# A change to a kernel

A Trainium2 kernel in raw Bass. Each change is traced through the code before it is run; then its result is given, and at the end why.

## The inputs

From the reference program:

~~~python
kernel_name = 'mk_prb_d1_jaxref_r8_855086'
_drawn_inputs = setup_inputs
def setup_inputs(seed: int=0):
    np.random.seed(seed)
    _w = jnp.asarray
    def _L0_attn_setup():
        import jax, jax.numpy as jnp
        import numpy as np
        DIM = 128
        NUM_HEADS = 16
        key = jax.random.key(seed)
        k_x, k_qw, k_qb, k_pw, k_pb = jax.random.split(key, 5)
        x = jax.random.normal(k_x, (2, 256, DIM), dtype=jnp.float32)
        s = 1.0 / np.sqrt(DIM)
        qkv_w = jax.random.uniform(k_qw, (3 * DIM, DIM), minval=-s, maxval=s, dtype=jnp.float32)
        qkv_b = jax.random.uniform(k_qb, (3 * DIM,), minval=-s, maxval=s, dtype=jnp.float32)
        proj_w = jax.random.uniform(k_pw, (DIM, DIM), minval=-s, maxval=s, dtype=jnp.float32)
        proj_b = jax.random.uniform(k_pb, (DIM,), minval=-s, maxval=s, dtype=jnp.float32)
        return {'x': x, 'qkv_w': qkv_w, 'qkv_b': qkv_b, 'proj_w': proj_w, 'proj_b': proj_b}
    _L0_attn_in = _L0_attn_setup()
    def _L0_ffn_setup():
        import jax, jax.numpy as jnp
        import numpy as np
        B, T, D, H, E, TOPK = (2, 256, 128, 512, 8, 2)
        def sq_relu(x):
            return jnp.square(jax.nn.relu(x))
        key = jax.random.key(seed)
        ks = jax.random.split(key, 6)
        s = 0.02
        return {'x': jax.random.normal(ks[0], (B, T, D), dtype=jnp.float32), 'W_router': jax.random.normal(ks[1], (D, E), dtype=jnp.float32) * s, 'W_up': jax.random.normal(ks[2], (E, D, H), dtype=jnp.float32) * s, 'W_down': jax.random.normal(ks[3], (E, H, D), dtype=jnp.float32) * s, 'W_sh_up': jax.random.normal(ks[4], (D, H), dtype=jnp.float32) * s, 'W_sh_down': jax.random.normal(ks[5], (H, D), dtype=jnp.float32) * s}
    _L0_ffn_in = _L0_ffn_setup()
    _d = {'L0_attn_x': _L0_attn_in['x'], 'L0_attn_qkv_w': _L0_attn_in['qkv_w'], 'L0_attn_qkv_b': _L0_attn_in['qkv_b'], 'L0_attn_proj_w': _L0_attn_in['proj_w'], 'L0_attn_proj_b': _L0_attn_in['proj_b'], 'L0_ffn_W_router': _L0_ffn_in['W_router'], 'L0_ffn_W_up': _L0_ffn_in['W_up'], 'L0_ffn_W_down': _L0_ffn_in['W_down'], 'L0_ffn_W_sh_up': _L0_ffn_in['W_sh_up'], 'L0_ffn_W_sh_down': _L0_ffn_in['W_sh_down']}
    _x0 = _d['L0_attn_x']
    _d['L0_attn_x'] = jax.random.normal(jax.random.fold_in(jax.random.key(seed), 1), (16, 256, 128), dtype=_x0.dtype)
    del _x0
    return _d
def setup_inputs(seed=0):
    import zlib
    import numpy as np
    out = dict(_drawn_inputs(seed))
    spreads = {}
    factors = {'L0_ffn_W_router': 3.229, 'L0_ffn_W_up': 3.105, 'L0_ffn_W_down': 2.84}
    for name, (base, spread) in spreads.items():
        noise = np.random.default_rng([zlib.crc32(name.encode()), seed]).standard_normal(out[name].shape)
        drawn = base * np.exp(spread * noise) if base else spread * noise
        out[name] = jnp.asarray(drawn.astype(out[name].dtype))
    for name, factor in factors.items():
        out[name] = (out[name] * factor).astype(out[name].dtype)
    return out
~~~

## The kernel

This version passes the check below. Parts that the changes do not touch are left out, as marked.

~~~python
from contextlib import ExitStack
import concourse.bass as bass
from concourse import mybir
F32 = mybir.dt.float32
F32R = mybir.dt.float32r
I32 = mybir.dt.int32
ALU = mybir.AluOpType
ACT = mybir.ActivationFunctionType
AX_X = mybir.AxisListType.X
P = 128
B, T, D = 16, 256, 128
NH, HD = 16, 8
QUADS, LANES = 4, 4
TT = T // P
TILES = B * TT
E, H = 8, 512
# ... lines 17 to 21 left out
VW = 32
ONE = 2 * HD
CHUNK = 4
CHUNKS = TILES // CHUNK
# ... lines 26 to 32 left out
ROUTED_AT = 8
TURN = {(-2, 3): 1, (-2, 5): 2, (-1, 0): 3, (-1, 2): 4, (-1, 4): 5, (-1, 6): 6, (-1, 7): 7}
ROUTE = {(-2, 2): 0, (-1, 1): 1, (-1, 3): 2, (-1, 4): 3, (-1, 5): 4, (-1, 7): 5, (0, 0): 6, (0, 1): 7}
# ... lines 36 to 41 left out
WIDE = 256
FILL = {(-2, 3): 22, (-1, 0): 16}
def build(nc, x, wqkvT, bqkv, wprojT, bproj, w_router, w_up, w_down, w_sup, w_sdown, slots, results, out):
    with ExitStack() as ctx:
        def sb(name, shape, dt=F32):
            return ctx.enter_context(nc.sbuf_tensor(name, shape, dt))
        def bank(name, n=1):
            return ctx.enter_context(nc.psum_tensor(name, [P, 512 * n], F32))
        def sem(name):
            return ctx.enter_context(nc.semaphore(name))
        X = sb("X", [P, TILES, D])
        xT_hi = sb("xT_hi", [P, B * T], F32R)
        xT_lo = sb("xT_lo", [P, B * T], F32R)
        up_hi = sb("up_hi", [P, H], F32R)
        up_lo = sb("up_lo", [P, H], F32R)
        block_w = sb("block_w", [P, 4, H])
        block_hi = sb("block_hi", [P, 2, H], F32R)
        block_lo = sb("block_lo", [P, 2, H], F32R)
        block_relu = sb("block_relu", [P, 2, 2 * T])
        down_w = sb("down_w", [P, FFNS, HC, D])
        w_hi = sb("w_hi", [P, E + 3 * D], F32R)
        w_lo = sb("w_lo", [P, E + 3 * D], F32R)
        wv_hi, wv_lo = (w[:, E:E + D] for w in (w_hi, w_lo))
# ... lines 65 to 67 left out
        ident = sb("ident", [P, P])
        bias = sb("bias", [P, 2])
        bias_rows = sb("bias_rows", [P, 2 * D])
# ... lines 71 to 84 left out
        gathered = sb("gathered", [P, 2, 2 * TT, D])
        resid = sb("resid", [P, 2, TT * D])
        early = sb("early", [P, EARLY, TT * D])
        later = sb("later", [P, 2, TILES * E])
        same = sb("same", [P, E])
        part_hi = sb("part_hi", [P, 2, 2, T], F32R)
        part_lo = sb("part_lo", [P, 2, 2, T], F32R)
        q_bands = sb("q_bands", [P, BANDS, QUADS, T], F32R)
        k_bands = sb("k_bands", [P, BANDS, QUADS, T], F32R)
        v_ones = sb("v_ones", [P, 2, TT, NH * VW])
        probs = sb("probs", [P, 4, 1024])
        maxes = sb("maxes", [P, 2, TT, LANES, 2])
        max_rows = sb("max_rows", [8, 2, T], F32R)
        out_raw = sb("out_raw", [P, 2, T])
        recips = sb("recips", [P, 2, 2 * TT * LANES])
        attn = sb("attn", [P, TT, D])
# ... lines 101 to 106 stand in the diff
        wst = gathered[:, 1].rearrange("p a d -> p (a d)")[:, 0:3 * D]
        xs = [a.rearrange("p (k d) -> p k d", d=D)[:, 2 * k:2 * k + 2]
# ... lines 109 to 114 stand in the diff
            w = TILES * E
            return down_w[:, LATE:].rearrange("p e c d -> p (e c d)")[:, k * w:k * w + w].rearrange("p (t e) -> p t e", e=E)
        sbank = bank("sbank", 2)
        tbank = bank("tbank", 2)
        obank = bank("obank")
        pbank = bank("pbank")
        wbank = bank("wbank")
        fbank = bank("fbank")
# ... lines 123 to 135 left out
        v_ones_set = sem("v_ones_set")
# ... lines 137 to 140 left out
        bias_in_bank = sem("bias_in_bank")
        bias_ready = sem("bias_ready")
# ... lines 143 to 147 left out
        wqk_split = sem("wqk_split")
        pooled_ready = sem("pooled_ready")
        chunk_turned = sem("chunk_turned")
# ... lines 151 to 156 stand in the diff
        same_ready = sem("same_ready")
        later_ready = sem("later_ready")
        tile_sums_done = sem("tile_sums_done")
# ... lines 160 to 179 left out
        resid_loaded = [sem("resid_loaded0"), sem("resid_loaded1")]
        resid_biased = sem("resid_biased")
        qk_projected = sem("qk_projected")
# ... lines 183 to 189 stand in the diff
        relu_ready = sem("relu_ready")
        hidden0_ready = sem("hidden0_ready")
        hidden1_ready = sem("hidden1_ready")
# ... lines 193 to 198 left out
        values_done = sem("values_done")
# ... lines 200 to 208 left out
        def wait(eng, s, n):
            if n > 0:
                eng.wait_ge(s, n)
# ... lines 212 to 233 left out
        def _(sp):
            xv = x.rearrange("b (t p) d -> p (b t) d", p=P)
            ov = out.rearrange("b (t p) d -> p (b t) d", p=P)
            def tokens(k, t0, t1):
                sp.dma_start(X[:, t0:t1, :], xv[:, t0:t1, :]).then_inc(tokens_loaded[k], 16)
            tokens(0, 0, 4)
            for k, (dst, src) in enumerate(((wst[:], wqkvT), (rows[0:1, 0:384], bqkv), (rows[0:1, 384:512], bproj),
                                            (wrouter[:], w_router))):
                sp.dma_start(dst, src).then_inc(weights_loaded[k], 16)
            tokens(1, 4, 12)
            tokens(2, 12, 20)
            sp.dma_start(rawsh, w_sup).then_inc(shared_up_loaded, 16)
            tokens(3, 20, 26)
            tokens(4, 26, 32)
            sp.dma_start(down_w[:, 0], w_sdown.rearrange("(c p) d -> p c d", p=P)).then_inc(shared_down_loaded, 16)
            rows_of = wprojT.rearrange("(n g q d) c -> n q g d c", n=2, g=2, q=LANES)
            for n in range(2):
                for q in range(LANES):
                    for g in range(2):
                        to = 64 * n + 16 * q + HD * g
                        sp.dma_start(wproj[to:to + HD], rows_of[n, q, g]).then_inc(weights_loaded[4], 16)
            sp.wait_ge(bands_set, 2)
            def residual(b):
                sp.dma_start(resid[:, b % 2, :].rearrange("p (t d) -> p t d", t=TT),
                             xv[:, b * TT:b * TT + TT, :]).then_inc(resid_loaded[b % 2], 16)
            def place(c, dst, src, part):
                sp.dma_start(dst[part::4, c % BANDS, :, :].bitcast(F32), src.bitcast(F32)).then_inc(bands_placed[c % 2], 16)
            def bands(c):
                r = c % 2
                sp.wait_ge(qk_hi_ready, c + 1)
                if c == 1:
                    sp.wait_ge(slots_zeroed, 32)
                wait(sp, scores_T_done, (c - BANDS + 1) * SLOTS)
# ... lines 267 to 270 left out
                sp.wait_ge(qk_lo_ready, c + 1)
                place(c, q_bands, part_lo[:, r, 0, :], 1)
                place(c, k_bands, part_lo[:, r, 1, :], 2)
            def maxima(c, n):
                sp.wait_ge(max_rows_ready, 2 * c + n + 1)
                sp.dma_start(q_bands[TOP::32, c % BANDS, 2 * n:2 * n + 2, :].bitcast(F32),
                             max_rows[:, n, :].bitcast(F32)).then_inc(maxes_placed[n], 16)
            def store(c):
                sp.wait_ge(batch_final, c + 1)
                sp.dma_start(ov[:, c * TT:c * TT + TT, :], X[:, c * TT:c * TT + TT, :]).then_inc(stored, 16)
            def body(b):
# ... lines 282 to 285 left out
                if has_maxima(b):
                    maxima(b + 1, 0)
                    wait(sp, batch_added, b)
# ... lines 289 to 298 left out
            def routed():
                sp.wait_ge(scattered[0], 16 * TILES)
                sp.wait_ge(scattered[1], 16 * TILES)
                def load(q, slot):
                    rows_ = slots[bass.ds(q * 2 * P, 2 * P), :].rearrange("(k p) d -> p k d", p=P)
                    sp.dma_start(xs[slot], rows_).then_inc(pair_loaded[slot], 16)
                def load_next(q, slot):
                    sp.wait_ge(pair_turned, q + 1)
                    load(q + 4, slot)
                    sp.wait_ge(block_lo_ready, q + 1)
                    load_w(q + 4, slot)
                def store_result(q, r):
                    sp.wait_ge(result_ready, q + 1)
                    rows_ = results[bass.ds(q * 2 * P, 2 * P), :].rearrange("(k p) d -> p k d", p=P)
                    sp.dma_start(rows_, ys[:, 2 * r:2 * r + 2, :]).then_inc(result_stored[r], 16)
                for q in range(4):
                    if q == 2:
                        sp.wait_ge(batch_projected, ROUTED_AT)
# ... lines 317 to 320 left out
                with sp.Fori(0, rounds) as i:
# ... lines 322 to 329 left out
            for b in ITERATIONS:
                body(b)
                if b in (1, 2, 4, 5):
                    if b == 4:
                        sp.wait_ge(block_expert_ready, 3)
# ... lines 335 to 340 stand in the diff
                    routed()
            for c in range(len(FINAL), B):
                store(c)
            sp.wait_ge(stored, 16 * B)
        @block.gpsimd
        def _(pool):
            nc.gpsimd.memset(ident[:], 0.0).then_inc(ident_ready, 1)
            pool.wait_ge(ident_ready, 1)
            nc.gpsimd.affine_select(out=ident[:], in_=ident[:], compare_op=ALU.not_equal, fill=1.0, base=0,
                                    pattern=[[-1, P]], channel_multiplier=1).then_inc(ident_ready, 1)
            nc.gpsimd.memset(k_bands[:].bitcast(F32), 1.0).then_inc(bands_set, 1)
            nc.gpsimd.memset(v_ones[:], 0.0).then_inc(v_ones_set, 1)
            pool.wait_ge(v_ones_set, 1)
            nc.gpsimd.memset(v_ones[:].rearrange("p r t (h c) -> p (r t h) c", c=VW)[:, :, ONE:ONE + 1], 1.0).then_inc(v_ones_set, 1)
            def selectors():
                nc.gpsimd.memset(sel, 1.0).then_inc(selectors_ready, 1)
                pool.wait_ge(selectors_ready, 1)
                nc.gpsimd.affine_select(out=sel[:, 0, :], in_=sel[:, 0, :], compare_op=ALU.is_gt, fill=0.0, base=0,
# ... lines 359 to 363 left out
            def add_bias(b):
                pool.wait_ge(resid_loaded[b % 2], 16 * (b // 2 + 1))
                x2 = resid[:, b % 2, :].rearrange("p (t d) -> p t d", t=TT)
                nc.gpsimd.tensor_tensor(x2, x2, bias_rows[:, D:].unsqueeze(1).to_broadcast([P, TT, D]),
                                        ALU.add).then_inc(resid_biased, 1)
# ... lines 369 to 392 left out
            for h in range(2):
                nc.gpsimd.tensor_copy(later[:, h, 0:TILES * E].rearrange("p (t e) -> p t e", e=E),
                                      same[:].unsqueeze(1).to_broadcast([P, TILES, E])).then_inc(later_ready, 1)
                pool.wait_ge(later_ready, 2 * h + 1)
                nc.gpsimd.affine_select(out=later[:, h, 0:TILES * E], in_=later[:, h, 0:TILES * E], compare_op=ALU.is_gt, fill=0.0,
                                        base=-P * h, pattern=[[1, TILES * E]], channel_multiplier=-1).then_inc(later_ready, 1)
# ... lines 399 to 401 left out
            for c in range(CHUNKS - POOLED, CHUNKS):
                for t in range(CHUNK * c, CHUNK * c + CHUNK):
# ... lines 404 to 410 stand in the diff
                    add_bias(b)
                if b == FIRST[0]:
                    pool.wait_ge(places_ready, 2)
                    pool.wait_ge(slots_zeroed, 32)
                if b == ROUTED_AT + 1:
# ... lines 416 to 421 stand in the diff
                        if FIRST <= (b, j) < (ROUTED_AT + 1, 0) and sent < 2 * TILES:
                            if k == 0:
# ... lines 424 to 426 left out
                    if b > ROUTED_AT:
# ... lines 428 to 430 left out
            for n in range(fetched, 4 * B):
                collect(n)
        @block.scalar
        def _(act):
            def high_part(c):
                act.wait_ge(chunk_turned, c + 1)
                nc.scalar.activation(xT_hi[:, 512 * c:512 * c + 512], t_half[c % 2], ACT.Copy).then_inc(xT_hi_ready, 1)
# ... lines 438 to 440 left out
            def standardise(c):
                for t in range(CHUNK * c, CHUNK * c + CHUNK):
                    ins = nc.scalar.activation(X[:, t, :], X[:, t, :], ACT.Identity, bias=norms[:, 2, t:t + 1],
                                               scale=norms[:, 1, t:t + 1])
                ins.then_inc(scaled_ready, 1)
            def prepare(c):
# ... lines 447 to 451 left out
                if c == 3:
                    roots(3, 3 * CHUNK, TILES)
# ... lines 454 to 457 left out
            roots(1, 0, CHUNK)
            high_part(0)
            act.wait_ge(bias_ready, 1)
            def after(b):
                if b == -2:
                    act.wait_ge(bands_set, 2)
                    some, all_ = 2 * QUADS * T, NT * D
                    src = q_bands[:, 1:3].rearrange("p c g t -> p (c g t)").bitcast(F32)
                    dst = slots.rearrange("(p t) d -> p (t d)", p=P)
                    act.dma_start(dst[:, 0:4 * some].rearrange("p (n w) -> p n w", w=some),
                                  src.unsqueeze(1).to_broadcast([P, 4, some])).then_inc(slots_zeroed, 16)
# ... lines 469 to 483 stand in the diff
                for qk in range(2):
                    ins = nc.scalar.activation(part_hi[:, c % 2, qk, :], pbank[:, qk * T:qk * T + T], ACT.Identity,
                                               bias=bias[:, qk:qk + 1])
                ins.then_inc(qk_hi_ready, 1)
            def keep_output(c, n):
                act.wait_ge(values_done, c * QUADS + 2 * n + 2)
                wait(act, out_turned, 2 * (c - 1) + n + 1)
                nc.scalar.activation(out_raw[:, n], obank[:, n * T:n * T + T], ACT.Copy).then_inc(out_kept, 1)
            def keep_maxima(c, n):
                act.wait_ge(maxes_turned, 2 * c + n + 1)
                wait(act, maxes_placed[n], 16 * c)
                a = T * (1 - n)
                nc.scalar.activation(max_rows[:, n, :], wbank[0:8, a:a + T], ACT.Copy).then_inc(max_rows_ready, 1)
            def keep_attn_T(c, with_maxima):
# ... lines 498 to 500 left out
                wait(act, batch_projected, c)
                nc.scalar.activation(attn_T[:], wbank[:, 0:T], ACT.Copy).then_inc(attn_T_ready, 1)
            def relu(c, n):
                act.wait_ge(up_done, 2 * c + n + 1)
                if n == 0:
                    wait(act, hidden1_ready, c)
                else:
                    act.wait_ge(hidden0_ready, c + 1)
                nc.scalar.activation(relu_T[:], fbank[:], ACT.Relu).then_inc(relu_ready, 1)
            def square(c):
                act.wait_ge(relu_ready, 2 * c + 1)
                wait(act, batch_projected, c)
                nc.scalar.activation(hidden_T[:, 0:2, :].rearrange("p c m -> p (c m)"), relu_T[:], ACT.Square).then_inc(hidden0_ready, 1)
            def body(b):
                F, A, N, Q = has_end(b), has_values(b), has_maxima(b), has_projections(b)
                for j in range(SLOTS):
                    if A:
                        act.wait_ge(scores_T_done, b * SLOTS + j + 1)
                        wait(act, values_done, b * QUADS + j // 2 - 1)
                        nc.scalar.activation(probs[:, j % 4, :], tbank[:], ACT.Exp, scale=SCALE).then_inc(exps_ready, 1)
# ... lines 521 to 533 left out
                    if j == 4 and F:
                        keep_attn_T(b - 1, N)
                    if j == 4 and N:
# ... lines 537 to 542 stand in the diff
                    act.wait_ge(s, n)
            def step(p, i, c):
                if has(p + 1):
                    act.wait_ge(block_w_loaded[(c + 1) % 4], i * 16 + ((c + 1) // 4 + 1) * 16)
                    wait_any(block_up_done, p * 2)
                    nc.scalar.activation(block_hi[:, (c + 1) % 2, :], block_w[:, (c + 1) % 4, :], ACT.Copy).then_inc(block_hi_ready, 1)
                if has(p):
                    for k in range(2):
                        act.wait_ge(block_up_done, p * 2 + (k + 1))
                        wait_any(block_squared, p * 2 + (k - 1))
                        nc.scalar.activation(block_relu[:, k, :], (t_half, (wbank[:], fbank[:]))[c % 2][k], ACT.Relu).then_inc(block_relu_ready, 1)
                if has(p + 1):
                    act.wait_ge(pair_turned, p + 2)
                    nc.scalar.activation(pair_hi[:].rearrange("p k d -> p (k d)"), s_half[0][:, 0:2 * P],
                                         ACT.Copy).then_inc(pair_hi_ready, 1)
                if has(p - 1):
# ... lines 559 to 561 left out
                    nc.scalar.activation(ys[:, 2 * r:2 * r + 2, :].rearrange("p k d -> p (k d)"), pbank[:, 0:2 * D],
                                         ACT.Copy).then_inc(result_ready, 1)
            for b in ITERATIONS:
# ... lines 565 to 570 stand in the diff
            chain = [0]
            def link(ins):
                chain[0] += 1
                ins.then_inc(dve_link, 1)
                dve.wait_ge(dve_link, chain[0])
            def statistics(t0, t1):
# ... lines 577 to 584 left out
                nc.vector.tensor_scalar(norms[:, 0, t0:t1], mean_var[:, t0:t1, 1], EPS, None, ALU.add).then_inc(variances_ready, 1)
# ... lines 586 to 601 left out
            def low_part(c):
                dve.wait_ge(xT_hi_ready, c + 1)
                cols = slice(512 * c, 512 * c + 512)
# ... lines 605 to 639 left out
            nc.vector.tensor_copy(bias_rows[:], wbank[:, 128:384]).then_inc(bias_ready, 1)
# ... lines 641 to 644 left out
            nc.vector.tensor_tensor(w_lo[:, 0:E], wrouter[:], w_hi[:, 0:E].bitcast(F32), ALU.subtract).then_inc(wrouter_split, 1)
            dve.wait_ge(ident_ready, 2)
            nc.vector.tensor_reduce(same[:], ident[:].rearrange("p (k e) -> p e k", e=E), AX_X, ALU.add).then_inc(same_ready, 1)
            dve.wait_ge(tokens_loaded[1], 16)
            statistics(CHUNK, 3 * CHUNK)
            Xf = X[:].rearrange("p t d -> p (t d)")
            def bc(ap):
                return ap.unsqueeze(2).to_broadcast([P, TILES, E])
            ends = tile_counts[:, 3, :]
            def choose(j):
                p, work, rest = table(0), table(3), table(4)
                wt = rank[:].unsqueeze(1).to_broadcast([P, TILES, E])
# ... lines 657 to 660 left out
                def first(k):
                    link(nc.vector.tensor_reduce(chosen_rows[:, 2, :], work, AX_X, ALU.max))
                    link(nc.vector.tensor_tensor(table(1 + k), work, bc(chosen_rows[:, 2, :]), ALU.is_equal))
# ... lines 664 to 670 stand in the diff
                if j == 2:
                    best(0, p)
                if j == 3:
                    first(0)
                if j == 4:
                    link(nc.vector.tensor_scalar(rest, table(1), -2.0, None, ALU.mult))
                    link(nc.vector.tensor_tensor(rest, rest, p, ALU.add))
                if j == 5:
                    best(1, rest)
                if j == 6:
                    first(1)
                    nc.vector.tensor_tensor(table(5), table(1), table(2), ALU.add).then_inc(chosen_ready, 1)
                if j == 7:
                    link(nc.vector.tensor_tensor(chosen_rows[:, 2, :], chosen_rows[:, 0, :], chosen_rows[:, 1, :], ALU.add))
                    link(nc.vector.tensor_scalar(chosen_rows[:, 2, :], chosen_rows[:, 2, :], 1e-6, None, ALU.add))
# ... lines 686 to 688 left out
            def place(j):
# ... lines 690 to 711 left out
                if j == 4:
# ... lines 713 to 717 left out
                    nc.vector.tensor_scalar(block_down[:], block_expert[:], 1.0, float(H), ALU.add, ALU.mult).then_inc(block_expert_ready, 1)
                    nc.vector.tensor_scalar(block_up[:], block_expert[:], float(P), None, ALU.mult).then_inc(block_expert_ready, 1)
            def low_qk(c):
                dve.wait_ge(qk_hi_ready, c + 1)
                for qk in range(2):
                    ins = nc.vector.scalar_tensor_tensor(
                        out=part_lo[:, c % 2, qk, :], in0=pbank[:, qk * T:qk * T + T], scalar=bias[:, qk:qk + 1],
                        in1=part_hi[:, c % 2, qk, :].bitcast(F32), op0=ALU.add, op1=ALU.subtract)
                ins.then_inc(qk_lo_ready, 1)
            def row_maxima(c, j):
                g, pair = j // 2, j % 2
                dve.wait_ge(scores_done, c * SLOTS + j + 1)
                wait(dve, maxes_turned, 2 * (c - 1) + g // 2 + 1)
                nc.vector.tensor_reduce(maxes[:, g // 2, :, 2 * pair:2 * pair + 2, g % 2].rearrange("p t q -> p q t"),
                                        sbank[:].rearrange("p (q t k) -> p q t k", q=2, t=TT), AX_X, ALU.max,
                                        negate=True).then_inc(maxes_ready, 1)
            def hidden1(c):
                dve.wait_ge(relu_ready, 2 * c + 2)
# ... lines 736 to 748 stand in the diff
                m = wbank[:, 0:TT * P].rearrange("p (t q c) -> p t q c", t=TT, q=LANES)
                nc.vector.reciprocal(recips[:, n, :].rearrange("p (t q g) -> p t q g", t=TT, q=LANES), m[:, :, :, ONE::HD]).then_inc(recips_ready, 1)
                dve.wait_ge(recips_ready, 2 * c + n + 1)
                for t in range(TT):
                    ins = nc.vector.tensor_tensor(
                        attn[:, t, 64 * n:64 * n + 64].rearrange("p (q g d) -> p q g d", q=LANES, g=2),
                        m[:, t, :, 0:ONE].rearrange("p q (g d) -> p q g d", g=2),
                        recips[:, n, :].rearrange("p (t q g) -> p t q g", t=TT, q=LANES)[:, t].unsqueeze(3).to_broadcast([P, LANES, 2, HD]),
                        ALU.mult)
                ins.then_inc(attn_ready, 1)
            def add_batch(c):
# ... lines 760 to 763 left out
                nc.vector.tensor_tensor(early[:, c, :] if c < EARLY else Xf[:, c * TT * D:(c + 1) * TT * D], fbank[:, 0:T], resid[:, c % 2, :],
                                        ALU.add).then_inc(batch_added, 1)
            def first_expert(c):
                dve.wait_ge(batch_added, c + 1)
                dve.wait_ge(rows_gathered[c % 2], (c // 2 + 1) * 64)
                for t in range(TT):
                    o = X[:, c * TT + t, :]
                    nc.vector.scalar_tensor_tensor(out=o, in0=gathered[:, c % 2, t, :], scalar=chosen_rows[:, 0, c * TT + t:c * TT + t + 1],
                                                   in1=early[:, c, t * D:t * D + D] if c < EARLY else o, op0=ALU.mult, op1=ALU.add).then_inc(first_expert_added, 1)
            def second_expert(c):
                dve.wait_ge(first_expert_added, (c + 1) * TT)
# ... lines 775 to 779 left out
            def body(b):
                F, A, N, Q = has_end(b), has_values(b), has_maxima(b), has_projections(b)
                for j in range(SLOTS):
                    if (b, j) in TURN:
                        prepare(TURN[b, j])
                    for k in CHOOSE.get((b, j), ()):
# ... lines 786 to 788 left out
                    if N:
# ... lines 790 to 794 left out
                    if j == 2 and Q:
                        low_qk(b + 2)
                    if j == 3 and F:
# ... lines 798 to 805 stand in the diff
                        add_batch(b - 1)
            def wait_any(s, n):
                if not isinstance(n, int) or n > 0:
                    dve.wait_ge(s, n)
            def step(p, i, c):
                if has(p + 1):
                    dve.wait_ge(block_hi_ready, p + 2)
                    nc.vector.tensor_tensor(block_lo[:, (c + 1) % 2, :], block_w[:, (c + 1) % 4, :],
                                            block_hi[:, (c + 1) % 2, :].bitcast(F32), ALU.subtract).then_inc(block_lo_ready, 1)
                if has(p):
                    for k in range(2):
# ... lines 817 to 819 left out
                        nc.vector.tensor_tensor(hr[:, c % 2, 2 * k:2 * k + 2, :].rearrange("p c m -> p (c m)"), block_relu[:, k, :],
                                                block_relu[:, k, :], ALU.mult).then_inc(block_squared, 1)
# ... lines 822 to 836 left out
        def _(pe):
            def three(o, lh, ll, rh, rl):
                nc.tensor.matmul(o, lh, rl, start=True, stop=False)
                nc.tensor.matmul(o, ll, rh, start=False, stop=False)
                return nc.tensor.matmul(o, lh, rh, start=False, stop=True)
            def transposed(c):
                if c == 0:
                    pe.wait_ge(tokens_ready, 1)
                elif c < CHUNKS - POOLED:
                    pe.wait_ge(scaled_ready, c)
                else:
                    pe.wait_ge(pooled_ready, c + 1 - (CHUNKS - POOLED))
                wait(pe, xT_lo_ready, c - 1)
                for t in range(CHUNK):
                    ins = nc.tensor.transpose(t_half[c % 2][:, t * P:t * P + P], X[:, CHUNK * c + t, :], ident[:])
                ins.then_inc(chunk_turned, 1)
# ... lines 853 to 865 stand in the diff
            for qk in range(2):
                a = 1024 + D * qk
                nc.tensor.matmul(wbank[:, qk:qk + 1], rows[0:1, a:a + D], rows[0:1, 512:513], start=True, stop=True)
            nc.tensor.matmul(wbank[:, 128:384], rows[0:1, 512:640], rows[0:1, 256:512],
                             start=True, stop=True).then_inc(bias_in_bank, 1)
            fill(6)
            transposed(0)
            fill(7)
            pe.wait_ge(wqk_split, 1)
            chosen = table(5).rearrange("p t e -> p (t e)")
            def sum_tiles():
                pe.wait_ge(chosen_ready, 1)
                pe.wait_ge(selectors_ready, 4)
                for h in range(2):
                    ins = nc.tensor.matmul(fbank[:, h * P:h * P + P], chosen[:, h * P:h * P + P], sel[:, 1, :], start=True, stop=True)
                ins.then_inc(tile_sums_done, 1)
            def count():
                pe.wait_ge(tile_sums_kept, 1)
                pe.wait_ge(later_ready, 4)
                n = TILES * E
                nc.tensor.matmul(fbank[:, 0:n], sel[:, 0, :], chosen, start=True, stop=False)
                for h in range(2):
                    nc.tensor.matmul(fbank[:, 0:n], tile_sums[:, h, :], later[:, h, 0:n], start=False, stop=h == 1)
                for h in range(2):
                    ins = nc.tensor.matmul(fbank[:, n:n + E], tile_sums[:, h, :], same[:], start=h == 0, stop=h == 1)
                ins.then_inc(counted, 1)
            def tokens_T(c):
                cols = slice(c * T, c * T + T)
# ... lines 894 to 913 stand in the diff
                    if c == 0:
                        pe.wait_ge(counts_kept, 1)
                else:
                    pe.wait_ge(relu_ready, 2 * c + 1)
                for k in range(2):
                    w = slice((2 * n + k) * P, (2 * n + k + 1) * P)
                    ins = three(fbank[:, k * T:k * T + T], up_hi[:, w], up_lo[:, w], *tokens_T(c))
                ins.then_inc(up_done, 1)
            def down_and_project(c, t):
                pe.wait_ge(hidden0_ready, c + 1)
                pe.wait_ge(hidden1_ready, c + 1)
                o, s = fbank[:, t * D:t * D + D], slice(t * P, t * P + P)
# ... lines 926 to 929 left out
                if t == TT - 1:
                    ins.then_inc(batch_projected, 1)
            def turn(c, n):
                pe.wait_ge(out_kept, 2 * c + n + 1)
                for t in range(TT):
                    ins = nc.tensor.transpose(wbank[:, t * P:t * P + P], out_raw[:, n, t * P:t * P + P], ident[:])
                ins.then_inc(out_turned, 1)
            def turn_maxima(c, n):
                pe.wait_ge(maxes_ready, c * SLOTS + 4 * n + 4)
                for t in range(TT):
                    a = T * (1 - n) + t * P
                    ins = nc.tensor.transpose(wbank[0:8, a:a + P], maxes[:, n, t].rearrange("p q g -> p (q g)"), ident[:])
                ins.then_inc(maxes_turned, 1)
            def turn_attn(c):
                pe.wait_ge(attn_ready, 2 * c + 2)
                for t in range(TT):
                    ins = nc.tensor.transpose(wbank[:, t * P:t * P + P], attn[:, t, :], ident[:])
                ins.then_inc(attn_turned, 1)
            def values(c, g):
# ... lines 949 to 954 stand in the diff
                for kt in range(TT):
                    for q in range(LANES):
                        e = probs[:, (2 * g + 1 - q // 2) % 4, (2 * (q % 2) + kt) * T:(2 * (q % 2) + kt + 1) * T]
                        at, n = (4 * g + q) * VW - HD * (g % 2), g // 2
                        ins = nc.tensor.matmul(obank[32 * q:32 * q + 32, n * T:n * T + T], v_ones[:, c % 2, kt, at:at + VW], e,
                                               start=kt == 0 and g % 2 == 0, stop=kt == 1 and g % 2 == 1)
                ins.then_inc(values_done, 1)
            def scores(b, j):
                N, A = has_maxima(b), has_values(b)
                g, pair = j // 2, j % 2
                r, r1 = b % BANDS, (b + 1) % BANDS
                if N:
                    if j == 0:
                        pe.wait_ge(bands_placed[(b + 1) % 2], 96 * ((b + 1) // 2 + 1))
                    wait(pe, maxes_ready, (b + 1) * SLOTS + j)
                if A:
# ... lines 971 to 974 left out
                    wait(pe, exps_ready, b * SLOTS + j)
# ... lines 976 to 991 left out
            def body(b):
                F, A, N, Q = has_end(b), has_values(b), has_maxima(b), has_projections(b)
                for j in range(SLOTS):
                    if b == -1 and j == 0:
                        pe.wait_ge(v_ones_set, 2)
                        pe.wait_ge(weights_loaded[4], 16 * NH)
# ... lines 998 to 1001 left out
                    if j == 0:
                        if A:
                            wait(pe, attn_ready, 2 * b - 1)
# ... lines 1005 to 1024 left out
                            turn(b - 1, 1)
                        if A:
                            values(b, 0)
# ... lines 1028 to 1035 stand in the diff
                        if N:
                            if b == 0:
                                pe.wait_ge(max_rows_ready, 2)
# ... lines 1039 to 1043 left out
                    if j == 6 and A:
                        if F:
                            pe.wait_ge(attn_T_ready, b)
                        if N:
                            pe.wait_ge(max_rows_ready, 2 * b + 3)
                        turn(b, 0)
                        values(b, 2)
                    if j == 7 and F:
                        down_and_project(b - 1, 1)
                    fill(FILL.get((b, j), 0))
                    if (b, j) in TURN:
                        transposed(TURN[b, j])
                    if (b, j) in ROUTE:
                        route(ROUTE[b, j])
            def wait_any(s, n):
                if not isinstance(n, int) or n > 0:
# ... lines 1060 to 1062 left out
            def step(p, i, c):
                if has(p):
# ... lines 1065 to 1068 left out
                    for m in range(HC):
                        o = (t_half, (wbank[:], fbank[:]))[c % 2][m // 2][:, m % 2 * T:m % 2 * T + T]
                        w = slice(m * P, m * P + P)
                        ins = three(o, block_hi[:, c % 2, w], block_lo[:, c % 2, w], xh, xl)
                        if m % 2:
                            ins.then_inc(block_up_done, 1)
                if has(p + 1):
                    pe.wait_ge(pair_loaded[(c + 1) % 4], i * 16 + ((c + 1) // 4 + 1) * 16)
                    for k in range(2):
                        ins = nc.tensor.transpose(s_half[0][:, k * P:k * P + P], xs[(c + 1) % 4][:, k, :], ident[:])
                    ins.then_inc(pair_turned, 1)
                if has(p - 1):
# ... lines 1081 to 1083 left out
                    for k in range(2):
                        for m in range(HC):
                            ins = nc.tensor.matmul(pbank[:, k * D:k * D + D], hr[:, (c - 1) % 2, m, k * P:k * P + P],
                                                   Dnf[:, bass.ds(at + m * D, D)], start=m == 0, stop=m == HC - 1)
                    ins.then_inc(pair_down_done, 1)
                if has(p + 1):
                    pe.reg_load(experts[(c - 1) % 2], block_down[0:1, bass.ds(p + 1, 1)])
            def routed():
# ... lines 1092 to 1098 stand in the diff
                pe.wait_ge(block_expert_ready, 2)
                pe.wait_ge(down_loaded, 16 * E)
                steps(step, pe)
                pe.wait_ge(result_ready, PAIRS)
            for b in ITERATIONS:
                body(b)
                if b == -1:
                    pe.wait_ge(xT_lo_ready, CHUNKS)
                if b == ROUTED_AT:
# ... lines 1108 to 1127 left out
~~~

## The check

Each version is built for the chip and then run in the instruction-level simulator with its race detector on. The run must end, and the outputs must be finite and agree with the reference within bounds. A version can fail by a data race, a semaphore race, a deadlock, NaN or inf, wrong values, a read of memory that it has not written, or a refusal by the build. The simulator fills memory that was never written with NaN and refuses most reads of bytes that still belong to an earlier tile.

## Change 1, to the kernel above

~~~diff
--- before.py
+++ after.py
@@ -101,6 +101,7 @@
         attn_T = sb("attn_T", [P, T])
         relu_T = sb("relu_T", [P, 2 * T])
         hidden_T = sb("hidden_T", [P, HC, T])
+        v_late = sb("v_late", [P, B - 10, TT * (E + D)])
         rows = probs[0:1].rearrange("p a b -> p (a b)")
         sel = gathered[:, 0, 0:2, :]
         rawsh = out_raw[:].rearrange("p n t -> p (n t)")
@@ -109,6 +110,15 @@
               for a in (gathered[:, 1].rearrange("p a d -> p (a d)"), relu_T[:]) for k in range(2)]
         hr = probs[:, 0:2].rearrange("p r (c m) -> p r c m", c=HC)
         ys = gathered[:, 0]
+        def v_home(c):
+            w = TT * (E + D)
+            if c < 7:
+                a = block_w[:].rearrange("p r h -> p (r h)")[:, c * w:c * w + w]
+            elif c < 10:
+                a = block_relu[:].rearrange("p r h -> p (r h)")[:, (c - 7) * w:(c - 6) * w]
+            else:
+                a = v_late[:, c - 10, :]
+            return a.rearrange("p (t w) -> p t w", t=TT)
         tile_sums = gathered[:, 0, 2:4, :]
         counts = down_w[:, LATE:].rearrange("p e c d -> p (e c d)")[:, 6 * TILES * E:7 * TILES * E + E]
         def table(k):
@@ -151,6 +161,7 @@
         xT_hi_ready = sem("xT_hi_ready")
         xT_lo_ready = sem("xT_lo_ready")
         logits_ready = sem("logits_ready")
+        v_kept = sem("v_kept")
         exp_logits_ready = sem("exp_logits_ready")
         dve_link = sem("dve_link")
         selectors_ready = sem("selectors_ready")
@@ -183,7 +194,6 @@
         qk_hi_ready = sem("qk_hi_ready")
         qk_lo_ready = sem("qk_lo_ready")
         bands_placed = [sem("bands_placed0"), sem("bands_placed1")]
-        v_projected = sem("v_projected")
         v_ready = sem("v_ready")
         attn_turned = sem("attn_turned")
         attn_T_ready = sem("attn_T_ready")
@@ -335,6 +345,7 @@
                     for e in {1: range(2), 2: range(2, 4), 4: range(4, 6), 5: range(6, 8)}[b]:
                         sp.dma_start(down_w[:, e + 1], w_down[e].rearrange("(c p) d -> p c d", p=P)).then_inc(down_loaded, 16)
                 if b == 6:
+                    sp.wait_ge(v_ready, 7)
                     for q in range(4):
                         load_w(q, q)
                 if b == ROUTED_AT:
@@ -404,7 +415,17 @@
                     ins = nc.gpsimd.tensor_scalar(X[:, t, :], X[:, t, :], mean_var[:, t, 0:1], norms[:, 1, t:t + 1],
                                                   ALU.subtract, ALU.mult)
                 ins.then_inc(pooled_ready, 1)
+            def keep_values(c):
+                pool.wait_ge(v_kept, c + 1)
+                wait(pool, values_done, (c - 1) * QUADS)
+                nc.gpsimd.tensor_tensor(
+                    v_ones[:, c % 2, :, :].rearrange("p t (h c) -> p t h c", c=VW)[:, :, :, 0:HD],
+                    v_home(c)[:, :, E:].rearrange("p t (h d) -> p t h d", d=HD),
+                    bias_rows[:, 0:D].rearrange("p (h d) -> p h d", d=HD).unsqueeze(1).to_broadcast([P, TT, NH, HD]),
+                    ALU.add).then_inc(v_ready, 1)
             pool.wait_ge(bias_ready, 1)
+            pool.wait_ge(v_ones_set, 2)
+            keep_values(0)
             sent, fetched = 0, 0
             for b in range(B):
                 if b < 2:
@@ -416,6 +437,8 @@
                     for r in range(2):
                         pool.wait_ge(result_stored[r], 16 * ((PAIRS + 1 - r) // 2))
                 for j in range(SLOTS):
+                    if j == 2 and b + 1 < B:
+                        keep_values(b + 1)
                     if b > 1 and j == 3:
                         add_bias(b)
                     for k in range(SHARE[j]):
@@ -469,15 +492,22 @@
                     act.dma_start(dst[:, 4 * some:], src[:, 0:all_ - 4 * some]).then_inc(slots_zeroed, 16)
             def routing(b, j):
                 if (b, j) == (0, 2):
-                    act.wait_ge(logits_ready, CHUNKS)
-                    nc.scalar.activation(table(0).rearrange("p t e -> p (t e)"), fbank[:, 0:TILES * E], ACT.Exp,
-                                         scale=-1.0).then_inc(exp_logits_ready, 1)
+                    act.wait_ge(v_kept, B)
+                    for c0, c1, a in ((0, 7, block_w), (7, 10, block_relu), (10, B, v_late)):
+                        n = (c1 - c0) * TT
+                        a = a[:].rearrange("p r h -> p (r h)")[:, 0:n * (E + D)].rearrange("p (t w) -> p t w", t=n)
+                        nc.scalar.activation(table(0)[:, c0 * TT:c1 * TT, :], a[:, :, 0:E], ACT.Exp, scale=-1.0).then_inc(exp_logits_ready, 1)
                 if (b, j) == (1, 0):
                     act.wait_ge(tile_sums_done, 1)
                     nc.scalar.activation(tile_sums.rearrange("p h d -> p (h d)"), fbank[:, 0:2 * P], ACT.Copy).then_inc(tile_sums_kept, 1)
                 if (b, j) == (1, 1):
                     act.wait_ge(counted, 1)
                     nc.scalar.activation(counts, fbank[:, 0:TILES * E + E], ACT.Copy).then_inc(counts_kept, 1)
+            def keep_route(c):
+                for h, b in enumerate((fbank, obank)):
+                    act.wait_ge(logits_ready, 2 * c + h + 1)
+                    nc.scalar.activation(v_home(2 * c + h), b[:].rearrange("p (t w) -> p t w", t=TT)[:, :, 0:E + D],
+                                         ACT.Copy).then_inc(v_kept, 1)
             def high_qk(c):
                 act.wait_ge(qk_projected, c + 1)
                 wait(act, bands_placed[c % 2], 96 * (c // 2))
@@ -537,6 +567,8 @@
                         keep_maxima(b + 1, 0)
                     if (b, j) in TURN:
                         prepare(TURN[b, j])
+                    if (b, j) in ROUTE:
+                        keep_route(ROUTE[b, j])
                     routing(b, j)
             def wait_any(s, n):
                 if not isinstance(n, int) or n > 0:
@@ -565,6 +597,7 @@
                 body(b)
                 after(b)
                 if b == ROUTED_AT:
+                    act.wait_ge(v_ready, 10)
                     steps(step, act)
         @block.vector
         def _(dve):
@@ -664,7 +697,7 @@
                 if j == 0:
                     for e in range(E):
                         nc.vector.memset(rank[:, e:e + 1], float(E - e))
-                    dve.wait_ge(exp_logits_ready, 1)
+                    dve.wait_ge(exp_logits_ready, 3)
                     link(nc.vector.tensor_scalar(p, p, 1.0, None, ALU.add))
                 if j == 1:
                     link(nc.vector.reciprocal(p, p))
@@ -736,13 +769,6 @@
                 wait(dve, batch_projected, c)
                 nc.vector.tensor_tensor(hidden_T[:, 2:4, :].rearrange("p c m -> p (c m)"), relu_T[:], relu_T[:],
                                         ALU.mult).then_inc(hidden1_ready, 1)
-            def keep_values(c):
-                dve.wait_ge(v_projected, c + 1)
-                nc.vector.tensor_tensor(
-                    v_ones[:, c % 2, :, :].rearrange("p t (h c) -> p t h c", c=VW)[:, :, :, 0:HD],
-                    pbank[:, 0:2 * D].rearrange("p (t h d) -> p t h d", t=TT, d=HD),
-                    bias_rows[:, 0:D].rearrange("p (h d) -> p h d", d=HD).unsqueeze(1).to_broadcast([P, TT, NH, HD]),
-                    ALU.add).then_inc(v_ready, 1)
             def normalise(c, n):
                 dve.wait_ge(out_turned, 2 * c + n + 1)
                 wait(dve, attn_turned, c)
@@ -798,8 +824,6 @@
                         normalise(b - 1, 1)
                     if j == 4 and F:
                         hidden1(b - 1)
-                    if j == 5 and N:
-                        keep_values(b + 1)
                     if j == 6 and A:
                         normalise(b, 0)
                     if j == 7 and F:
@@ -853,13 +877,16 @@
             def route(c):
                 pe.wait_ge(wrouter_split, 1)
                 pe.wait_ge(xT_lo_ready, c + 1)
-                for t in range(CHUNK * c, CHUNK * c + CHUNK):
-                    cols = slice(t * P, t * P + P)
-                    ins = three(fbank[:, t * E:t * E + WIDE], xT_hi[:, cols], xT_lo[:, cols], w_hi[:, 0:WIDE], w_lo[:, 0:WIDE])
-                ins.then_inc(logits_ready, 1)
+                for h, b in enumerate((fbank, obank)):
+                    wait(pe, v_kept, 2 * c + h - 1)
+                    for t in range(TT):
+                        a = (2 * c + h) * T + t * P
+                        cols = slice(a, a + P)
+                        ins = three(b[:, t * WIDE:t * WIDE + WIDE], xT_hi[:, cols], xT_lo[:, cols], w_hi[:, 0:WIDE], w_lo[:, 0:WIDE])
+                    ins.then_inc(logits_ready, 1)
             def fill(n):
                 for _ in range(n):
-                    nc.tensor.matmul(obank[:, 0:P], ident[:], ident[:], start=True, stop=True)
+                    nc.tensor.matmul(wbank[:, 384:512], ident[:], ident[:], start=True, stop=True)
             pe.wait_ge(ident_ready, 2)
             fill(11)
             pe.wait_ge(bias_spread, 1)
@@ -894,20 +921,10 @@
                 return xT_hi[:, cols], xT_lo[:, cols]
             def project(c):
                 pe.wait_ge(xT_lo_ready, c // 2 + 1)
-                wait(pe, v_ready, c - 1)
+                wait(pe, qk_lo_ready, c)
                 for qk in range(2):
                     ins = three(pbank[:, qk * T:qk * T + T], wqk_hi[:, qk, :], wqk_lo[:, qk, :], *tokens_T(c))
                 ins.then_inc(qk_projected, 1)
-            def project_values(c):
-                if c + 1 < B:
-                    pe.wait_ge(qk_lo_ready, c + 2)
-                else:
-                    pe.wait_ge(v_ready, c)
-                h, l = tokens_T(c)
-                for t in range(TT):
-                    s = slice(t * P, t * P + P)
-                    ins = three(pbank[:, t * D:t * D + D], h[:, s], l[:, s], wv_hi, wv_lo)
-                ins.then_inc(v_projected, 1)
             def up(c, n):
                 if n == 0:
                     wait(pe, batch_added, c)
@@ -949,6 +966,8 @@
                 pe.wait_ge(exps_ready, c * SLOTS + 2 * g + 2)
                 if g == 0:
                     pe.wait_ge(v_ready, c + 1)
+                    if c == 0:
+                        pe.wait_ge(v_kept, B)
                     wait(pe, out_kept, 2 * c)
                 if g == 2:
                     pe.wait_ge(out_kept, 2 * c + 1)
@@ -1028,8 +1047,6 @@
                     if j == 3:
                         if F:
                             up(b - 1, 1)
-                        if N:
-                            project_values(b + 1)
                     if j == 4:
                         if F:
                             turn_attn(b - 1)
@@ -1092,7 +1109,6 @@
                 pe.wait_ge(maxes_ready, (ROUTED_AT + 2) * SLOTS)
                 pe.wait_ge(exps_ready, (ROUTED_AT + 1) * SLOTS)
                 pe.wait_ge(qk_lo_ready, ROUTED_AT + 3)
-                pe.wait_ge(v_ready, ROUTED_AT + 2)
                 pe.wait_ge(attn_ready, 2 * ROUTED_AT + 1)
                 pe.wait_ge(max_rows_ready, 2 * ROUTED_AT + 3)
                 pe.wait_ge(batch_added, ROUTED_AT)
~~~

### Trace

1. The diff in order.
- `v_late` is new: [P, 6, 272] fp32, 6528 bytes per partition.
- `v_home(c)` puts 272 columns per batch in `block_w` (c<7), `block_relu` (7..9) or `v_late` (10..15).
- `v_kept` is added and `v_projected` removed.
- SP waits `v_ready` 7 before `load_w`.
- `keep_values` moves from DVE to Pool and reads `v_home`; keep(0) is in the prologue, keep(b+1) at slot j=2.
- The ACT routing step takes three Exps from SBUF; new `keep_route` copies `fbank` and `obank`.
- ACT waits `v_ready` 10 before its routed steps; DVE waits `exp_logits_ready` 3.
- `route` writes one batch per bank, and `logits_ready` rises twice per call.
- `fill` moves from `obank[:, 0:P]` to `wbank[:, 384:512]`.
- `project` waits `qk_lo_ready`, and `project_values` goes away.
- `values` waits `v_kept` B for c=0; a `v_ready` wait leaves `routed`.

2. Sizes. `block_w` holds 4*512=2048 columns, and batch 6 ends at 7*272=1904. `block_relu` holds 1024, and batch 9 ends at 816. `v_late` has exactly 6*272=1632. The Exp views take n=14, 6 and 12 tiles of 136, which are the same extents, and go to `table(0)` tiles 0..14, 14..20, 20..32. Every logit is covered. The total SBUF space cannot be formed because declarations are left out.

3. Does a route overwrite a bank before it is kept? Batch 2c in `fbank` waits `v_kept` 2c-1, so batch 2c-2, its last holder, has been copied. Batch 2c+1 in `obank` waits 2c, so batch 2c-1 has been copied. For c=0 no wait is issued. For c=3 the waits are 5 and 6; for c=7, 13 and 14. ACT waits `logits_ready` 2c+h+1, which is 1, 2 on the first call and 15, 16 on the last. Columns t*256..t*256+256 fill the bank exactly for t=0,1. The t=1 `start=True` clears bits for the whole bank only after the t=0 group has ended, so nothing is lost.

4. Could these waits form a cycle? PE calls route(6) at the end of (0,0) and route(7) at the end of (0,1); ACT keeps them at the same slots, after the Exp of that slot. The g=0 call, `values(0, 0)`, needs `exps_ready` 2 and then `v_kept` 16. Line 1026 with its slot test left out stands between the j=0 part and the j=3 part; two exps fit slot 2, after route(7). No cycle appears, and `values` cannot touch `obank` before ACT has read it.

5. Are the value weights in columns E..E+D ready at the first route? `w_hi[:, 0:WIDE]` and `w_lo[:, 0:WIDE]` were already read whole by `route` after `wrouter_split`. Those columns now carry meaning, and their writers are among lines left out. The printed `w_lo[:, 0:E]` write comes late in the DVE prologue. Nothing printed contradicts their readiness.

6. Pool `keep_values`. All operands are in SBUF, legal for GpSimd. It waits `v_kept` c+1. For `v_ones[:, c % 2]` it waits `values_done` 4(c-1), meaning batches 0..c-2 are finished, and c-2 is the last user of that slot. For c=1 the value is 0 and slot 1 is fresh; for c=15 it is 56. The memsets are covered by `v_ones_set` 2 and the bias by `bias_ready` 1. PE body b+1 needs `v_ready` b+2, given at Pool's slot 2 of body b. At b=9 Pool first waits for `result_stored`, while PE body 9 needs only `v_ready` 10 from Pool's b=8. Collect waits are left out; slots 0 and 1 would have to wait on DVE's next body to block, and nothing printed shows that.

7. Reuse of the homes. SP overwrites `block_w` after `v_ready` 7, so keeps 0..6 have read it. The ACT Exp read at (0,2) is older: keep(6) waits `values_done` 20, whose matmuls waited on later ACT exps, so the read is ordered. ACT overwrites `block_relu` after `v_ready` 10. Both closed by those waits.

8. `pbank`. `project(c)` waits `qk_lo_ready` c, so DVE has read batch c-1; `low_qk` itself waited `qk_hi_ready`, so ACT has too. Before routed use, `qk_lo_ready` 11 covers project(10). Since values no longer pass through `pbank`, the removed waits guarded nothing that remains.

9. `fill` in `wbank`. At (-2,3) and (-1,0) `wbank` precedes the first maxima turn, which needs scores from body -1. The prologue is different. PE issues `matmul(wbank[:, 128:384], ...).then_inc(bias_in_bank, 1)`, then at once `fill(6)`, `transposed(0)`, `fill(7)`. DVE reads the same bank: `tensor_copy(bias_rows[:], wbank[:, 128:384])`. Columns 384:512 are disjoint from 128:384, but the Trainium skill (PSUM page) says that TensorE writing and VectorE reading one bank and quadrant together raises `PSUM_COLLISION` at disjoint columns too, and that guarding goes by bank. Both accesses span all 128 partitions of one bank.

10. Could a left-out wait order them? For `fill(6)` to come before the read, DVE would have to wait on something PE raises after it; the first such signal is `chunk_turned` at the end of `transposed(0)`. For `fill(7)` to come after the read, PE would have to wait, no later than inside `transposed(0)`, for something that follows the read (`tokens_ready`). The two exclude each other: a read after `chunk_turned` cannot precede `transposed(0)`'s own wait. If the read comes early, `fill(6)` is loose; if late, `fill(7)` is. PE's `wqk_split` wait stands after `fill(7)`. So at least one batch of fills is unordered against the DVE read, whatever the hidden lines hold. With `obank` this could not arise, since nobody read it there.

11. Is bank granularity how this kernel guards elsewhere? `values` with g=2 waits `out_kept` 2c+1 before writing columns 256:512 while ACT reads 0:256, and `turn(b, 0)` waits `max_rows_ready` although the maxima for n=0 lie at 256:512. Both are bank-level guards on disjoint columns, which the fills now lack.

12. Weighing. The routing, homes, counts and Pool move close on their waits. The missing order between the prologue fills and the DVE read of `wbank` stands on every schedule; actual overlap in time depends on when DVE reaches its copy. The forecast is a data race of the PSUM bank kind, met in the prologue before any value error could show.

Verdict before the run: it fails with a data race (chance of passing: 27 in 100).

### Result

The version failed with a data race.

~~~text
PsumBankConflict: PSUM bank conflict (core 0): DVE READ(wbank) and the earlier PE WRITE(wbank) both use PSUM bank 6, partitions 0-31, and nothing orders them: the earlier instruction is PE instruction #31 and engine DVE is only synchronized with PE instructions through #24.
Prior Instruction I-3712 :  PE Matmult out=[dt.float32@wbank_set+384:[[512, 128], [1, 128]]] in=[dt.float32@ident_set:[[128, 128], [1, 128]], dt.float32@ident_set:[[128, 128], [1, 128]]] start_tensor_calc=True stop_tensor_calc=True tile_size=(128, 128) tile_position=(0, 0) 
Current Instruction I-2483 : DVE TensorCopy wait:S[bias_in_bank]>=1 out=[dt.float32@bias_set:[[2, 128], [1, 2]]] in=[dt.float32@wbank_set:[[512, 128], [1, 2]]] 
~~~

## Trying a fix

Steps 9 and 10 found this fault. PE #31 is a prologue fill at `wbank` column 384; DVE, synchronized only through PE #24, reads columns 0:2 into `bias`, a copy left out of print. Prologue fills need `obank`; later ones, following `wrouter_split`, can keep `wbank`.

~~~diff
--- before.py
+++ after.py
@@ -885,7 +885,7 @@
                         ins = three(b[:, t * WIDE:t * WIDE + WIDE], xT_hi[:, cols], xT_lo[:, cols], w_hi[:, 0:WIDE], w_lo[:, 0:WIDE])
                     ins.then_inc(logits_ready, 1)
-            def fill(n):
+            def fill(n, o=obank):
                 for _ in range(n):
-                    nc.tensor.matmul(wbank[:, 384:512], ident[:], ident[:], start=True, stop=True)
+                    nc.tensor.matmul(o[:, 384:512], ident[:], ident[:], start=True, stop=True)
             pe.wait_ge(ident_ready, 2)
             fill(11)
@@ -1068,5 +1068,5 @@
                     if j == 7 and F:
                         down_and_project(b - 1, 1)
-                    fill(FILL.get((b, j), 0))
+                    fill(FILL.get((b, j), 0), wbank)
                     if (b, j) in TURN:
                         transposed(TURN[b, j])
~~~

The prologue fills land in `obank`, which nobody reads before `route(0)` rewrites it on the same engine. The fills at (-2, 3) and (-1, 0) stay in `wbank`: `route(0)` has waited for `wrouter_split`, which DVE raises after its bias copies, and the first maxima turn comes later. No count or space changes. The remaining risk is a second fault among left-out lines, such as another use of `block_w` or the Pool collects. Chance of passing: 82 in 100.

The patched version passed the check.

The run confirms that with the prologue fills in `obank` and the `FILL` ones in `wbank` the check passes; the patched version was not run on a chip. This cures the fault, adds no wait, and gives up only the prologue part of the fills' move. That DVE makes the `bias` copy before it raises `wrouter_split`, and that no other engine reads `obank` before `route(0)`, rested on left-out lines; the `bias_rows` copy is printed ahead of `wrouter_split`. No second place to mend shows.

## Why change 1 failed

The deciding rule is in the message and in the Trainium skill's PSUM page: accesses by two engines to one bank and quadrant need an order, whatever columns they touch. Before the change the prologue fills wrote `obank`, which no printed line reads there, so they needed no order against DVE's bias reads.

On a chip the prologue fills come right where DVE wakes, so an overlap would raise `PSUM_COLLISION` and could return wrong bias values; not run.

The trace in hindsight. Steps 9 and 10 decided it. Step 9 used the printed copy into `bias_rows`; the reported read is another one, in the same bank. Recounted: the ends 1904, 816 and 1632, the waits 20 and 56, and `qk_lo_ready` 11 agree. Step 9 is incomplete for the fills at (-2,3) and (-1,0): it set them against the maxima only, while what orders them after the `bias_rows` copy is the `wrouter_split` wait in `route(0)` at (-2,2). Steps 4, 5 and 6 leaned on left-out lines; the patched version keeps that code, and its pass settles their doubts for the check only.

To carry over. When dummy matmuls move to another PSUM bank, list every read or write of that bank by another engine in the quadrants the fills write, whatever its columns, and find the waits that order each fill against it. A semaphore raised by a matmul before the fills does not cover them.
